# A change to a kernel

A Trainium2 kernel in raw Bass. Each change is traced through the code before it is run; then its result is given, and at the end why.

## The inputs

From the reference program:

~~~python
kernel_name = 'mk_xattn_ffn_d2_seqx_r2_b8a53c'
~~~

The reference program's inputs, by name, type and shape:

~~~text
x: float32 [16, 100, 512]
ctx_1024: float32 [16, 722, 512]
L0_xattn_Wq: float32 [1024, 512]
L0_xattn_bq: float32 [1024]
L0_xattn_Wk: float32 [1024, 512]
L0_xattn_bk: float32 [1024]
L0_xattn_Wv: float32 [1024, 512]
L0_xattn_bv: float32 [1024]
L0_xattn_Wo: float32 [512, 1024]
L0_xattn_bo: float32 [512]
L0_ffn_Wg: float32 [512, 8]
L0_ffn_W1: float32 [8, 512, 2048]
L0_ffn_b1: float32 [8, 2048]
L0_ffn_W2: float32 [8, 2048, 512]
L0_ffn_b2: float32 [8, 512]
L1_xattn_Wq: float32 [512, 512]
L1_xattn_bq: float32 [512]
L1_xattn_Wkv: float32 [512, 1024]
L1_xattn_bkv: float32 [1024]
L1_xattn_Wproj: float32 [512, 512]
L1_xattn_bproj: float32 [512]
L1_ffn_Wr: float32 [512, 8]
L1_ffn_br: float32 [8]
L1_ffn_W1: float32 [8, 512, 512]
L1_ffn_b1: float32 [8, 512]
L1_ffn_W2: float32 [8, 512, 512]
L1_ffn_b2: float32 [8, 512]
~~~

## The kernel

This version passes the check below. Parts that the changes do not touch are left out, as marked.

~~~python
from contextlib import ExitStack
import concourse.bass as bass
from concourse import mybir
import numpy as np
F32 = mybir.dt.float32
F32R = mybir.dt.float32r
F16 = mybir.dt.float16
BF16 = mybir.dt.bfloat16
I32 = mybir.dt.int32
U32 = mybir.dt.uint32
ALU = mybir.AluOpType
ACT = mybir.ActivationFunctionType
AX_X = mybir.AxisListType.X
P = 128
NB = 16
NQ = 100
NT = NB * NQ
NK = 722
D = 512
DC = D // P
KT = 6
KR = 121
NKP = KT * KR
KA = 362
KH = NK // 2
KPAD = 724
TW = 512
TT = TW // P
E = 8
REP = P // E
EPS = 1e-5
SLOT_MAX = 200
ROWS = NT + SLOT_MAX
TABLE_W = D + E
def f32(ap):
    return ap.bitcast(F32)
# ... lines 37 to 46 stand in the diff
        self.eng, self.sem, self.start, self.n = eng, sem, start, 0
    def step(self, ins):
        self.n += 1
        ins.then_inc(self.sem, 1)
    def wait(self):
        self.eng.wait_ge(self.sem, self.start + self.n)
    def link(self, ins):
        self.step(ins)
        self.wait()
def wait_first(eng, sem, value, passed):
    eng.wait_ge(sem, value)
    eng.sem_inc(passed, 1)
class Stage:
    def __init__(self, nc, ctx, tag):
        self.nc, self.ctx, self.tag = nc, ctx, tag
        self.sems = []
        ctx.callback(self.clear)
    def clear(self):
        if self.sems:
            self.nc.clear_and_free_semaphores(self.sems)
            self.nc.all_engine_barrier()
    def sb(self, name, shape, dt):
        return self.ctx.enter_context(self.nc.sbuf_tensor(f"{self.tag}_{name}", shape, dt))
    def ps(self, name, shape, dt=F32):
        return self.ctx.enter_context(self.nc.psum_tensor(f"{self.tag}_{name}", shape, dt))
    def sem(self, name):
        self.sems.append(self.nc.alloc_semaphore(f"{self.tag}_{name}"))
        return self.sems[-1]
def layernorm_stats(nc, dve, chain, x_all, bufs, var_ready, std_ready):
    stats, moments, veps, std, rstd, tmp = bufs
    for b in range(NB):
        ins = nc.vector.bn_stats(stats[:, b, :], x_all[:, b, :])
    chain.link(ins)
    for b in range(NB):
        ins = nc.vector.bn_aggr(moments[:, b, :], stats[:, b, :])
    chain.link(ins)
    nc.vector.tensor_scalar(veps[:], moments[:, :, 1], EPS, None, ALU.add).then_inc(var_ready, 1)
    dve.wait_ge(std_ready, 1)
    chain.link(nc.vector.reciprocal(rstd[:], std[:]))
    chain.link(nc.vector.tensor_tensor(tmp[:], rstd[:], rstd[:], ALU.mult))
    chain.link(nc.vector.tensor_tensor(tmp[:], tmp[:], veps[:], ALU.mult))
    chain.link(nc.vector.tensor_scalar(tmp[:], tmp[:], -0.5, 1.5, ALU.mult, ALU.add))
    chain.link(nc.vector.tensor_tensor(rstd[:], rstd[:], tmp[:], ALU.mult))
def layernorm_buffers(st):
    return (st.sb("stats", [NQ, NB, 6], F32), st.sb("moments", [NQ, NB, 2], F32), st.sb("veps", [NQ, NB], F32),
            st.sb("std", [NQ, NB], F32), st.sb("rstd", [NQ, NB], F32), st.sb("newton", [NQ, NB], F32))
def setup_stage(nc, ident):
    with ExitStack() as ctx:
        st = Stage(nc, ctx, "setup")
# ... lines 96 to 105 left out
def query_stage(nc, tag, ident, x_rows, wq_t, bq_cols, scale, queries):
    T = wq_t.shape[1] // P
    CG = 4
    NG = NB // CG
    with ExitStack() as ctx:
        st = Stage(nc, ctx, tag)
# ... lines 112 to 114 left out
        xt_hi = st.sb("xt_hi", [P, DC, NT], F32R)
        xt_lo = st.sb("xt_lo", [P, DC, NT], F32R)
        w_raw = st.sb("w_raw", [P, DC, T * P], F32)
        w_hi = st.sb("w_hi", [P, DC, T * P], F32R)
        w_lo = st.sb("w_lo", [P, DC, T * P], F32R)
        bias = st.sb("bias", [P, T], F32)
# ... lines 121 to 123 left out
        xp = [st.ps(f"xp{i}", [P, DC, P]) for i in range(2)]
        qp = [st.ps(f"qp{i}", [P, CG * NQ]) for i in range(4)]
# ... lines 126 to 128 left out
        w_hi_done, w_lo_done, bias_done = st.sem("w_hi_done"), st.sem("w_lo_done"), st.sem("bias_done")
        q_done, q_val_done, q_hi_done, q_lo_done = (st.sem(n) for n in ("q_done", "q_val_done", "q_hi_done", "q_lo_done"))
        q_stored = [st.sem(f"q_stored{i}") for i in range(2)]
        with nc.Block() as block:
            @block.sync
            def _(sp):
                sp.dma_start(x_all[:], x_rows.rearrange("(b p) d -> p b d", p=NQ)).then_inc(x_in, 16)
                sp.dma_start(w_raw[:], wq_t.rearrange("(c p) n -> p c n", p=P)).then_inc(w_in, 16)
                sp.dma_start(bias[:], bq_cols).then_inc(b_in, 16)
# ... lines 138 to 144 left out
            def _(pool):
                pool.wait_ge(w_in, 16)
                nc.gpsimd.tensor_copy(w_hi[:], w_raw[:]).then_inc(w_hi_done, 1)
                pool.wait_ge(w_hi_done, 1)
                nc.gpsimd.tensor_tensor(w_lo[:], w_raw[:], f32(w_hi[:]), ALU.subtract).then_inc(w_lo_done, 1)
            @block.vector
            def _(dve):
                def split_low(b):
                    dve.wait_ge(xt_hi_done, b + 1)
                    cols = slice(b * NQ, (b + 1) * NQ)
                    nc.vector.tensor_tensor(xt_lo[:, :, cols], xp[b % 2][:, :, 0:NQ], f32(xt_hi[:, :, cols]),
                                            ALU.subtract).then_inc(xt_lo_done, 1)
# ... lines 157 to 159 left out
                for b in range(NB):
                    nc.vector.tensor_scalar(x_all[:, b, :], x_all[:, b, :], moments[:, b, 0:1], rstd[:, b:b + 1],
                                            ALU.subtract, ALU.mult).then_inc(xn_ready, 1)
# ... lines 163 to 166 left out
                nc.vector.tensor_scalar(bias_s[:], bias[:], scale, None, ALU.mult).then_inc(bias_done, 1)
                with dve.Fori(0, NG) as g:
                    for t in range(T):
# ... lines 170 to 172 left out
                        val = q_val[:, t % 2].rearrange("p (b q) -> p b q", b=CG)
                        nc.vector.tensor_copy(q_out[:, t % 2, :, 0, :], val).then_inc(q_hi_done, 1)
                        dve.wait_ge(q_hi_done, n + 1)
                        nc.vector.tensor_tensor(q_out[:, t % 2, :, 1, :], val, f32(q_out[:, t % 2, :, 0, :]),
                                                ALU.subtract).then_inc(q_lo_done, 1)
            @block.scalar
            def _(act):
                act.wait_ge(var_ready, 1)
                nc.scalar.activation(std[:], veps[:], ACT.Sqrt).then_inc(std_ready, 1)
                for b in range(NB):
                    act.wait_ge(xt_done, b + 1)
                    nc.scalar.activation(xt_hi[:, :, b * NQ:(b + 1) * NQ], xp[b % 2][:, :, 0:NQ],
                                         ACT.Copy).then_inc(xt_hi_done, 1)
                act.wait_ge(bias_done, 1)
                with act.Fori(0, NG) as g:
                    for t in range(T):
                        n = g * T + t
                        act.wait_ge(q_done, n + 1)
                        if t >= 2:
                            act.wait_ge(q_lo_done, n - 1)
                        elif T >= 2:
                            act.wait_ge(q_lo_done, (g * T) * 1 + 0)
                        nc.scalar.activation(q_val[:, t % 2], qp[t % 4][:], ACT.Identity, bias=bias_s[:, t:t + 1],
                                             scale=scale).then_inc(q_val_done, 1)
            @block.tensor
            def _(pe):
                for b in range(NB):
                    pe.wait_ge(xn_ready, b + 1)
                    if b >= 2:
                        pe.wait_ge(xt_lo_done, b - 1)
                    for c in range(DC):
                        last = nc.tensor.transpose(xp[b % 2][:, c, 0:NQ], x_all[:, b, c * P:(c + 1) * P],
                                                   ident[0:NQ, 0:NQ])
                    last.then_inc(xt_done, 1)
                pe.wait_ge(xt_lo_done, NB)
                pe.wait_ge(w_lo_done, 1)
                with pe.Fori(0, NG) as g:
                    cols = bass.ds(g * (CG * NQ), CG * NQ)
                    for t in range(T):
                        if t >= 4:
                            pe.wait_ge(q_val_done, g * T + t - 3)
                        else:
                            pe.wait_ge(q_val_done, g * T)
                        product(nc, qp[t % 4][:], [
                            ((w_hi[:, c, t * P:(t + 1) * P], w_lo[:, c, t * P:(t + 1) * P]),
                             (xt_hi[:, c, cols], xt_lo[:, c, cols])) for c in range(DC)]).then_inc(q_done, 1)
def attention_pass(nc, tag, ident, first_tile, HP, ctx_t, wk_t, wv_t, bk_cols, bv_cols, queries, attended):
    HD = P // HP
# ... lines 221 to 233 stand in the diff
    def slot_count(b, u):
        return (b + 1) * UN + (order.index(u) - 1)
    def unit_count(b, u):
        return slot_count(b - u[3], u)
    def bank_free(b, u):
        n = order.index(u)
        before = [m for m in range(n) if m % BANKS == n % BANKS]
        if before:
            return slot_count(b, order[before[-1]])
        last = [m for m in range(UN) if m % BANKS == n % BANKS][-1]
        return slot_count(b, order[last]) - UN
    with ExitStack() as ctx:
        st = Stage(nc, ctx, tag)
        wk_hi, wk_lo, wv_hi, wv_lo = (st.sb(n, [P, DC, TW], F32R) for n in ("wk_hi", "wk_lo", "wv_hi", "wv_lo"))
        c_raw = st.sb("c_raw", [P, DC, NKP], F32)
        c_hi = st.sb("c_hi", [P, 2, DC, NKP], F32R)
        c_lo = st.sb("c_lo", [P, 2, DC, NKP], F32R)
        k_hi = st.sb("k_hi", [P, TT, KPAD], F32R)
        k_lo = st.sb("k_lo", [P, TT, KPAD], F32R)
        v_hi = st.sb("v_hi", [KR, 2, KT, TW], F32R)
        v_lo = st.sb("v_lo", [KR, 2, KT, TW], F32R)
        q_in = st.sb("q_in", [P, NH, 2, NQ], F32R)
        work = st.sb("work", [P, 4 * TW], F32)
        w_raw = work[:, :].rearrange("p (c n) -> p c n", c=DC)
        probs = work[0:NQ, 0:2 * NKP].rearrange("p (a n) -> p a n", a=2)
        pt_hi = st.sb("pt_hi", [KR, KT, HP, NQ], F32R)
        pt_lo = st.sb("pt_lo", [KR, KT, HP, NQ], F32R)
        o_t = st.sb("o_t", [P, 2, TT, NQ], F32)
        bk = st.sb("bk", [P, TT], F32)
        bv = st.sb("bv", [P, TT], F32)
        neg_max = st.sb("neg_max", [NQ, 2], F32)
# ... lines 265 to 271 stand in the diff
        b_in, zeroed = st.sem("b_in"), st.sem("zeroed")
        ctx_in, ctx_hi_done, ctx_split = st.sem("ctx_in"), st.sem("ctx_hi_done"), st.sem("ctx_split")
        unit_done, unit_hi, unit_lo = st.sem("unit_done"), st.sem("unit_hi"), st.sem("unit_lo")
        q_loaded = [st.sem(f"q_loaded{t}") for t in range(TT)]
        s_done, max_done, exp_done, inv_done, p_done = (st.sem(n) for n in ("s_done", "max_done", "exp_done", "inv_done", "p_done"))
        t_done, t_hi, t_lo = st.sem("t_done"), st.sem("t_hi"), st.sem("t_lo")
        pv_done, o_done = st.sem("pv_done"), st.sem("o_done")
        o_stored = [st.sem(f"o_stored{i}") for i in range(2)]
        passed = st.sem("passed")
        def head(b, k):
            return b * NH + k
        def group(b, t):
# ... lines 284 to 309 stand in the diff
                if s[0] == "turn" and out and out[-1][0] == "scores" and s[2] != out[-1][1]:
                    out.insert(len(out) - 1, s)
                else:
                    out.append(s)
            return out
        def batches(eng, program):
            with eng.Fori(0, NB // 2 - 1) as i:
                program(i * 2, 0, False)
                program(i * 2 + 1, 1, False)
            program(NB - 2, 0, False)
            program(NB - 1, 1, True)
        with nc.Block() as block:
            @block.sync
            def _(sp):
                def load_ctx(b):
                    sp.dma_start(c_raw[:], ctx_t[bass.ds(b, 1)].rearrange("o (c p) k -> p (o c) k", p=P)).then_inc(ctx_in, 16)
                def load_q(b, t):
                    for j in range(HP):
                        rows = slice(j * HD, (j + 1) * HD)
                        sp.dma_start(f32(q_in[rows, t * HP + j]),
                                     queries[rows, bass.ds(b, 1), first_tile + t].rearrange("p o a q -> p (o a) q")
                                     ).then_inc(q_loaded[t], 16)
                sp.dma_start(w_raw, wk_t.rearrange("(c p) n -> p c n", p=P)).then_inc(w_in, 16)
                load_ctx(0)
                sp.dma_start(bk[:], bk_cols).then_inc(b_in, 16)
                sp.dma_start(bv[:], bv_cols).then_inc(b_in, 16)
                sp.wait_ge(zeroed, 1)
                for t in range(TT):
                    load_q(0, t)
                sp.wait_ge(w_hi_done, 1)
                sp.wait_ge(w_lo_done, 1)
                sp.dma_start(w_raw, wv_t.rearrange("(c p) n -> p c n", p=P)).then_inc(w_in, 16)
                sp.wait_ge(ctx_split, 1)
                load_ctx(1)
                def program(b, par, last):
                    if not isinstance(b, int):
                        sp.wait_ge(ctx_split, b + 2)
                        load_ctx(b + 2)
                    if not last:
                        for t in range(TT):
                            sp.wait_ge(s_done, head(b, (t + 1) * HP - 1) + 1)
                            load_q(b + 1, t)
                    sp.wait_ge(o_done, group(b, TT - 1) + 1)
                    sp.dma_start(attended[:, bass.ds(b, 1), first_tile:first_tile + TT].rearrange("p o t q -> p (o t) q"),
                                 o_t[:, par]).then_inc(o_stored[par], 16)
                batches(sp, program)
                for par in range(2):
                    sp.wait_ge(o_stored[par], 16 * NB // 2)
            @block.gpsimd
            def _(pool):
                def split_ctx(b, par):
                    wait_first(pool, ctx_in, b * 16 + 16, passed)
# ... lines 362 to 368 stand in the diff
                        b = i * 2 + par
                        pool.wait_ge(unit_done, slot_count(b - 2, K(3, 1, 0)))
# ... lines 371 to 379 stand in the diff
                    if kind == "k":
                        lo, n = (0, KA) if half == 0 else (KA, NK - KA)
# ... lines 382 to 394 stand in the diff
                pe.wait_ge(ctx_split, 1)
                seen_v = False
                for n, u in enumerate(sorted((u for u in order if u[3]), key=order.index)):
                    if u[0] == "v" and not seen_v:
                        seen_v = True
                        pe.wait_ge(w_hi_done, 2)
                        pe.wait_ge(w_lo_done, 2)
                    free = bank_free(-1, u)
                    unit(-1, u, free if free > 0 else None)
                def program(b, par, last):
                    par_of[0] = par
                    for s in slots(b, par, last):
                        if s[0] == "scores":
                            k = s[1]
                            t = k // HP
                            g = head(b, k)
# ... lines 411 to 420 stand in the diff
                            g = head(s[1], s[2])
                            pe.wait_ge(p_done, g + 1)
                            pe.wait_ge(t_lo, g)
                            for j in range(KT):
                                mm = nc.tensor.transpose(tp[0:KR, j // 3, (j % 3) * NQ:(j % 3 + 1) * NQ],
# ... lines 426 to 435 stand in the diff
                            cols = slice(t * P, (t + 1) * P)
                            pe.wait_ge(t_lo, head(vb, (t + 1) * HP - 1) + 1)
                            if t == 0:
                                pe.wait_ge(unit_lo, unit_count(vb, V(5)))
                            pe.wait_ge(o_done, group(vb, t))
                            product(nc, pv[:, 0:HP * NQ], [
                                ((v_hi[:, vp, j, cols], v_lo[:, vp, j, cols]), (pt_hi[:, j], pt_lo[:, j]))
                                for j in range(KT)]).then_inc(pv_done, 1)
                batches(pe, program)
            @block.scalar
# ... lines 446 to 451 stand in the diff
                def unit(count, u, par):
                    kind, t, half, rel = u
                    act.wait_ge(unit_done, count)
                    if kind == "k":
                        lo, n = (0, KA) if half == 0 else (KA, NK - KA)
                        ins = nc.scalar.activation(k_hi[:, t, lo:lo + n], up[bank_of[u]][:, 0:n], ACT.Identity,
                                                   bias=bk[:, t:t + 1])
                    else:
                        ins = nc.scalar.activation(v_hi[:, (par + rel) % 2, t], up[bank_of[u]][0:KR, :], ACT.Copy)
                    ins.then_inc(unit_hi, 1)
                for u in order:
                    if u[3]:
                        unit(slot_count(-1, u), u, 1)
                def program(b, par, last):
                    steps = list(slots(b, par, last))
                    for s in reorder(steps):
                        if s[0] == "scores":
                            k = s[1]
# ... lines 470 to 476 stand in the diff
                            act.wait_ge(t_done, g + 1)
# ... lines 478 to 484 stand in the diff
            def _(dve):
# ... lines 486 to 494 stand in the diff
                def unit(count, u, par):
                    kind, t, half, rel = u
                    dve.wait_ge(unit_hi, count)
                    if kind == "k":
                        lo, n = (0, KA) if half == 0 else (KA, NK - KA)
                        ins = nc.vector.scalar_tensor_tensor(out=k_lo[:, t, lo:lo + n], in0=up[bank_of[u]][:, 0:n],
                                                             scalar=bk[:, t:t + 1], in1=f32(k_hi[:, t, lo:lo + n]),
                                                             op0=ALU.add, op1=ALU.subtract)
                    else:
                        vp = (par + rel) % 2
                        ins = nc.vector.tensor_tensor(v_lo[:, vp, t], up[bank_of[u]][0:KR, :], f32(v_hi[:, vp, t]),
                                                      ALU.subtract)
                    ins.then_inc(unit_lo, 1)
                for u in order:
                    if u[3]:
                        unit(slot_count(-1, u), u, 1)
                def normalise(b, k):
                    g = head(b, k)
                    dve.wait_ge(exp_done, g + 1)
                    nc.vector.reciprocal(row_inv[:, k % 2:k % 2 + 1], row_sum[:, k % 2:k % 2 + 1]).then_inc(inv_done, 1)
                    dve.wait_ge(inv_done, g + 1)
                    nc.vector.tensor_scalar(probs[:, k % 2, 0:NK], probs[:, k % 2, 0:NK], row_inv[:, k % 2:k % 2 + 1],
                                            None, ALU.mult).then_inc(p_done, 1)
                def program(b, par, last):
                    waiting = None
                    for s in slots(b, par, last):
                        if s[0] == "scores":
# ... lines 522 to 528 stand in the diff
                                normalise(b, k)
                                waiting = None
                        elif s[0] == "turn":
                            g = head(s[1], s[2])
                            dve.wait_ge(t_hi, g + 1)
                            h = s[2] % HP
                            nc.vector.tensor_tensor(pt_lo[:, :, h, :].rearrange("p (a j) q -> p a j q", a=2),
                                                    tp[0:KR, :, 0:3 * NQ].rearrange("p a (j q) -> p a j q", j=3),
                                                    f32(pt_hi[:, :, h, :]).rearrange("p (a j) q -> p a j q", a=2),
                                                    ALU.subtract).then_inc(t_lo, 1)
# ... lines 539 to 547 stand in the diff
                            if t == 0:
                                dve.wait_ge(o_stored[op], pair_of(vb, op) * 16)
                            for j in range(HP):
                                rows = slice(j * HD, (j + 1) * HD)
                                ins = nc.vector.tensor_scalar(o_t[rows, op, t, :], pv[rows, j * NQ:(j + 1) * NQ],
                                                              bv[rows, t:t + 1], None, ALU.add)
                            ins.then_inc(o_done, 1)
                def pair_of(b, par):
                    return pair[0]
                pair = [0]
                with dve.Fori(0, NB // 2 - 1) as i:
                    pair[0] = i
                    program(i * 2, 0, False)
                    program(i * 2 + 1, 1, False)
                pair[0] = NB // 2 - 1
                program(NB - 2, 0, False)
                program(NB - 1, 1, True)
def output_stage(nc, tag, ident, x_rows, wo_t, bo, attended, wg, bg_cols, acc, table, logits_t, logits, gated):
    T = wo_t.shape[0] // P
    CG = 4
    NG = NB // CG
    with ExitStack() as ctx:
        st = Stage(nc, ctx, tag)
        x_all = st.sb("x", [NQ, NB, D], F32)
        ln = layernorm_buffers(st)
        stats, moments, veps, std, rstd, _ = ln
        bo_all = st.sb("bo", [NQ, D], F32)
        zero = st.sb("zero", [NQ, TABLE_W], F32)
        g_raw = st.sb("g_raw", [P, DC, P], F32)
        g_hi = st.sb("g_hi", [P, DC, P], F32R)
        g_lo = st.sb("g_lo", [P, DC, P], F32R)
        bg = st.sb("bg", [P, 1], F32)
        step = st.sem("step")
        x_in, w_in, b_in, o_in = st.sem("x_in"), st.sem("w_in"), st.sem("b_in"), [st.sem(f"o_in{i}") for i in range(2)]
        x_done = st.sem("x_done")
        with ExitStack() as inner:
            it = Stage(nc, inner, tag + "a")
            w_raw = it.sb("w_raw", [P, T, D], F32)
            w_hi = it.sb("w_hi", [P, T, D], F32R)
            w_lo = it.sb("w_lo", [P, T, D], F32R)
            o_raw = it.sb("o_raw", [P, 2, T, NQ], F32)
            o_hi = it.sb("o_hi", [P, 2, T, NQ], F32R)
            o_lo = it.sb("o_lo", [P, 2, T, NQ], F32R)
            yp = [it.ps(f"yp{i}", [P, D]) for i in range(2)]
            w_hi_done, w_lo_done, g_hi_done, g_lo_done = (it.sem(n) for n in ("w_hi_done", "w_lo_done", "g_hi_done", "g_lo_done"))
            o_hi_done, o_lo_done, y_done, x_biased = (it.sem(n) for n in ("o_hi_done", "o_lo_done", "y_done", "x_biased"))
            with nc.Block() as block:
                @block.sync
                def _(sp):
                    sp.dma_start(w_raw[:], wo_t.rearrange("(t p) n -> p t n", p=P)).then_inc(w_in, 16)
# ... lines 598 to 608 left out
                def _(pool):
                    pool.wait_ge(w_in, 16)
                    nc.gpsimd.tensor_copy(w_hi[:], w_raw[:]).then_inc(w_hi_done, 1)
# ... lines 612 to 614 left out
                    nc.gpsimd.tensor_tensor(g_lo[:], g_raw[:], f32(g_hi[:]), ALU.subtract).then_inc(g_lo_done, 1)
                    pool.wait_ge(g_lo_done, 1)
                @block.scalar
                def _(act):
                    with act.Fori(0, NB // 2) as i:
                        for par in range(2):
                            act.wait_ge(o_in[par], i * 16 + 16)
                            act.wait_ge(y_done, i * 2)
                            nc.scalar.activation(o_hi[:, par], o_raw[:, par], ACT.Copy).then_inc(o_hi_done, 1)
                @block.vector
                def _(dve):
                    nc.vector.memset(zero[:], 0.0)
                    dve.wait_ge(w_hi_done, 1)
                    nc.vector.tensor_tensor(w_lo[:], w_raw[:], f32(w_hi[:]), ALU.subtract).then_inc(w_lo_done, 1)
# ... lines 629 to 638 left out
                    with dve.Fori(0, NB // 2) as i:
                        for par in range(2):
# ... lines 641 to 643 left out
                            nc.vector.tensor_tensor(o_lo[:, par], o_raw[:, par], f32(o_hi[:, par]),
                                                    ALU.subtract).then_inc(o_lo_done, 1)
# ... lines 646 to 649 left out
                def _(pe):
                    pe.wait_ge(w_hi_done, 1)
                    pe.wait_ge(w_lo_done, 1)
                    with pe.Fori(0, NB // 2) as i:
                        for par in range(2):
# ... lines 655 to 657 left out
                            product(nc, yp[par][0:NQ, :], [
                                ((o_hi[:, par, t], o_lo[:, par, t]), (w_hi[:, t], w_lo[:, t])) for t in range(T)
                            ]).then_inc(y_done, 1)
        with ExitStack() as inner:
            it = Stage(nc, inner, tag + "b")
            xn = it.sb("xn", [NQ, NB, D], F32)
            xt_hi = it.sb("xt_hi", [P, DC, NT], F32R)
            xt_lo = it.sb("xt_lo", [P, DC, NT], F32R)
            xp = [it.ps(f"xp{i}", [P, DC, P]) for i in range(2)]
            lp = [it.ps(f"lp{i}", [P, CG * NQ]) for i in range(2)]
            tp = it.ps("tp", [P, NB, E])
# ... lines 669 to 679 left out
            with nc.Block() as block:
# ... lines 681 to 695 left out
                def _(dve):
                    chain = Chain(dve, step)
                    layernorm_stats(nc, dve, chain, x_all, ln, var_ready, std_ready)
                    def split_low(b):
                        dve.wait_ge(xt_hi_done, b + 1)
                        cols = slice(b * NQ, (b + 1) * NQ)
                        nc.vector.tensor_tensor(xt_lo[:, :, cols], xp[b % 2][:, :, 0:NQ], f32(xt_hi[:, :, cols]),
                                                ALU.subtract).then_inc(xt_lo_done, 1)
                    for b in range(NB):
                        nc.vector.tensor_scalar(xn[:, b, :], x_all[:, b, :], moments[:, b, 0:1], rstd[:, b:b + 1],
                                                ALU.subtract, ALU.mult).then_inc(xn_ready, 1)
# ... lines 707 to 719 left out
                    if gated:
                        dve.wait_ge(lt_copied, 1)
                        chain.link(nc.vector.tensor_reduce(top[:], logits[:], AX_X, ALU.max))
                        nc.vector.tensor_tensor(soft[:], logits[:], top[:, :].unsqueeze(2).broadcast_to([NQ, NB, E]),
                                                ALU.subtract).then_inc(shifted, 1)
# ... lines 725 to 732 left out
                def _(act):
                    act.wait_ge(var_ready, 1)
                    nc.scalar.activation(std[:], veps[:], ACT.Sqrt).then_inc(std_ready, 1)
                    for b in range(NB):
                        act.wait_ge(xt_done, b + 1)
                        nc.scalar.activation(xt_hi[:, :, b * NQ:(b + 1) * NQ], xp[b % 2][:, :, 0:NQ],
                                             ACT.Copy).then_inc(xt_hi_done, 1)
                    if gated:
                        act.wait_ge(shifted, 1)
                        nc.scalar.activation(soft[:], soft[:], ACT.Exp).then_inc(soft_ready, 1)
# ... lines 743 to 746 left out
                def _(pe):
                    for b in range(NB):
# ... lines 749 to 751 left out
                        for c in range(DC):
# ... lines 753 to 755 left out
                    for g in range(NG):
# ... lines 757 to 760 left out
                        product(nc, lp[g % 2][:], [((g_hi[:, c], g_lo[:, c]), (xt_hi[:, c, cols], xt_lo[:, c, cols]))
                                                   for c in range(DC)]).then_inc(l_done, 1)
# ... lines 763 to 766 left out
def route_stage(nc, tag, ident, logits_t, logits, choose, slots, capacity, slot_rows):
    NS = slots // NQ
    EXP_ONES = 0x7F800000
    with ExitStack() as ctx:
        st = Stage(nc, ctx, tag)
# ... lines 772 to 779 left out
        count_ps = st.ps("count_ps", [P, NB, E])
        rows_ps = st.ps("rows_ps", [P, E * NS, 2])
# ... lines 782 to 788 left out
        if choose == "tokens":
# ... lines 790 to 793 left out
            part = st.sb("part", [P, 8], I32)
# ... lines 795 to 800 left out
            cut = st.sb("cut", [P, 2 * E], F32)
# ... lines 802 to 805 left out
            sum_ps = st.ps("sum_ps", [P, 8])
            cut_ps = st.ps("cut_ps", [P, 2 * E])
# ... lines 808 to 821 left out
        def search(dve, chain):
# ... lines 823 to 828 left out
            for j in range(8):
                ins = nc.vector.tensor_scalar(part[:, j:j + 1], lane[:], 28 - 4 * j, None, ALU.logical_shift_left)
# ... lines 831 to 843 left out
            for j in range(8):
                chain.link(nc.vector.tensor_tensor(cand[:, 0:1], prefix[:], part[:, j:j + 1], ALU.bitwise_or))
# ... lines 846 to 874 left out
        with nc.Block() as block:
# ... lines 876 to 897 left out
            def _(dve):
# ... lines 899 to 923 left out
                ps = rows_ps[0:NQ].rearrange("p (e s) c -> p e s c", e=E)
                dm = dummy[:, :].unsqueeze(1).broadcast_to([NQ, E, NS])
                chain.link(nc.vector.tensor_tensor(tmp2[:], ps[:, :, :, 1], dm, ALU.mult))
                chain.link(nc.vector.tensor_tensor(tmp3[:], dm, tmp2[:], ALU.subtract))
                chain.link(nc.vector.tensor_tensor(tmp2[:], ps[:, :, :, 0], tmp3[:], ALU.add))
# ... lines 929 to 950 left out
def ffn_stage(nc, tag, ident, table, acc, slot_rows, w1, b1_cols, w2, b2, slots, act_func):
    NS = slots // NQ
    FF = w1.shape[2]
    FQ = 4
    NQD = FF // (FQ * P)
    FT = FQ * NQD
    with ExitStack() as ctx:
        st = Stage(nc, ctx, tag)
        w1_raw = st.sb("w1_raw", [P, 2, DC, FQ * P], F32)
        w2_raw = st.sb("w2_raw", [P, 2, FQ, D], F32)
        w1_hi, w1_lo = st.sb("w1_hi", [P, 2, DC, FQ * P], F32R), st.sb("w1_lo", [P, 2, DC, FQ * P], F32R)
# ... lines 962 to 966 left out
        xe_hi = st.sb("xe_hi", [P, 2, DC, slots], F32R)
        xe_lo = st.sb("xe_lo", [P, 2, DC, slots], F32R)
# ... lines 969 to 972 left out
        yp = [st.ps(f"yp{s}", [P, D]) for s in range(NS)]
        hp = [st.ps(f"hp{i}", [P, slots]) for i in range(2)]
        xp = [st.ps(f"xp{i}", [P, DC, P]) for i in range(2)]
# ... lines 976 to 991 left out
        with nc.Block() as block:
# ... lines 993 to 1017 left out
            def _(pool):
# ... lines 1019 to 1026 left out
                def w2_low(n, par):
                    pool.wait_ge(w2_hi_d, n + 1)
                    nc.gpsimd.tensor_tensor(w2_lo[:, par], w2_raw[:, par], f32(w2_hi[:, par]), ALU.subtract).then_inc(w2_lo_d, 1)
# ... lines 1030 to 1045 left out
            def _(act):
                def x_high(e, par):
                    for s in range(NS):
                        act.wait_ge(x_turned, e * NS + s + 1)
                        nc.scalar.activation(xe_hi[:, par, :, s * NQ:(s + 1) * NQ], xp[s % 2][:, :, 0:NQ],
                                             ACT.Copy).then_inc(x_hi, 1)
                def w_high(par, uses):
                    act.wait_ge(w_in[par], uses * 32)
                    nc.scalar.activation(w1_hi[:, par], w1_raw[:, par], ACT.Copy).then_inc(w1_hi_d, 1)
                    nc.scalar.activation(w2_hi[:, par], w2_raw[:, par], ACT.Copy).then_inc(w2_hi_d, 1)
# ... lines 1056 to 1058 left out
                def program(e, ep, i, last):
                    for q in range(NQD):
                        u = ep * NQD + q
                        for f in range(FQ):
                            m = (e * NQD + q) * FQ + f
                            act.wait_ge(h_done, m + 1)
                            nc.scalar.activation(h_val[:, f % 2], hp[f % 2][:], act_func,
                                                 bias=b1[:, bass.ds(m, 1)]).then_inc(h_val_d, 1)
# ... lines 1067 to 1072 left out
            def _(dve):
                def x_low(e, par):
                    for s in range(NS):
                        dve.wait_ge(x_hi, e * NS + s + 1)
                        cols = slice(s * NQ, (s + 1) * NQ)
                        nc.vector.tensor_tensor(xe_lo[:, par, :, cols], xp[s % 2][:, :, 0:NQ], f32(xe_hi[:, par, :, cols]),
                                                ALU.subtract).then_inc(x_lo, 1)
                def w1_low(n, par):
                    dve.wait_ge(w1_hi_d, n + 1)
                    nc.vector.tensor_tensor(w1_lo[:, par], w1_raw[:, par], f32(w1_hi[:, par]), ALU.subtract).then_inc(w1_lo_d, 1)
                w1_low(0, 0)
                x_low(0, 0)
                def program(e, ep, i, last):
                    for q in range(NQD):
                        for f in range(FQ):
# ... lines 1088 to 1091 left out
                            nc.vector.tensor_tensor(h_lo[:, f % 2], h_val[:, f % 2], f32(h_hi[:, f % 2]),
                                                    ALU.subtract).then_inc(h_lo_d, 1)
# ... lines 1094 to 1108 left out
            def _(pe):
                def turn(e, par, gathers):
                    pe.wait_ge(gathered[par], gathers * (16 * NS))
                    for s in range(NS):
                        pe.wait_ge(x_lo, e * NS + max(s - 1, 0))
                        for c in range(DC):
# ... lines 1115 to 1117 left out
                turn(0, 0, 1)
                def program(e, ep, i, last):
                    def second(q, f):
                        m = (e * NQD + q) * FQ + f
                        par = (ep * NQD + q) % 2
                        first, final = q == 0 and f == 0, q == NQD - 1 and f == FQ - 1
# ... lines 1124 to 1126 left out
                        for s in range(NS):
                            if first:
# ... lines 1129 to 1131 left out
                            for k, (w, mv) in enumerate(ops):
                                mm = nc.tensor.matmul(yp[s][0:NQ, :], w, mv, start=(first and k == 0), stop=(final and k == 2))
                            if final:
# ... lines 1135 to 1137 left out
                    for q in range(NQD):
                        par = (ep * NQD + q) % 2
                        pe.wait_ge(w1_lo_d, e * NQD + q + 1)
                        for f in range(FQ):
                            cols = slice(f * P, (f + 1) * P)
                            product(nc, hp[f % 2][:], [
                                ((w1_hi[:, par, c, cols], w1_lo[:, par, c, cols]), (xe_hi[:, ep, c], xe_lo[:, ep, c]))
                                for c in range(DC)]).then_inc(h_done, 1)
# ... lines 1146 to 1148 left out
                        if q == NQD // 2 and ahead(ep, last):
                            turn(e + 1, 1 - ep, i + 1 + ep)
                    second(*before)
                experts(pe, program)
def final_stage(nc, acc, out_rows):
    with ExitStack() as ctx:
        st = Stage(nc, ctx, "final")
# ... lines 1156 to 1161 left out
def two_layers_kernel(nc, a, out):
    scratch = lambda name, shape, dt=F32: nc.dram_tensor(name, shape, dt).ap()
    with ExitStack() as ctx:
# ... lines 1165 to 1171 left out
        for layer in layers:
            n = layer["n"]
            T = layer["inner"] // P
# ... lines 1175 to 1234 left out
~~~

## The check

Each version is built for the chip and then run in the instruction-level simulator with its race detector on. The run must end, and the outputs must be finite and agree with the reference within bounds. A version can fail by a data race, a semaphore race, a deadlock, NaN or inf, wrong values, a read of memory that it has not written, or a refusal by the build. The simulator fills memory that was never written with NaN and refuses most reads of bytes that still belong to an earlier tile.

## Change 1, to the kernel above

~~~diff
--- before.py
+++ after.py
@@ -37,10 +37,10 @@
 def three_passes(hi_lo_w, hi_lo_m):
     (w_hi, w_lo), (m_hi, m_lo) = hi_lo_w, hi_lo_m
     return [(w_lo, m_hi), (w_hi, m_lo), (w_hi, m_hi)]
-def product(nc, out, chunks):
+def product(nc, out, chunks, first=True, final=True):
     todo = [p for c in chunks for p in three_passes(*c)]
     for n, (w, m) in enumerate(todo):
-        last = nc.tensor.matmul(out, w, m, start=(n == 0), stop=(n == len(todo) - 1))
+        last = nc.tensor.matmul(out, w, m, start=(first and n == 0), stop=(final and n == len(todo) - 1))
     return last
 class Chain:
     def __init__(self, eng, sem, start=0):
@@ -221,13 +221,16 @@
     NH = TT * HP
     K = lambda t, h, rel: ("k", t, h, rel)
     V = lambda j: ("v", j, 0, 1)
+    TURN = "turn"
     if NH == 8:
         plan = [[K(3, 0, 0), K(3, 1, 0)], [V(0)], [K(0, 0, 1), K(0, 1, 1)], [V(1), V(2)],
-                [K(1, 0, 1), K(1, 1, 1)], [V(3)], [K(2, 0, 1), K(2, 1, 1)], [V(4), V(5)]]
+                [K(1, 0, 1), K(1, 1, 1)], [V(3)], [K(2, 0, 1), K(2, 1, 1)], [V(4), TURN, V(5)]]
     else:
-        plan = [[K(3, 0, 0)], [K(3, 1, 0)], [V(0)], [V(1)], [K(0, 0, 1)], [K(0, 1, 1)], [V(2)], [],
-                [K(1, 0, 1)], [K(1, 1, 1)], [V(3)], [V(4)], [K(2, 0, 1)], [K(2, 1, 1)], [], [V(5)]]
-    order = [u for slot in plan for u in slot]
+        plan = [[K(3, 0, 0)], [K(3, 1, 0)], [V(0)], [("a", V(1))],
+                [K(0, 0, 1)], [K(0, 1, 1)], [("b", V(1)), ("a", V(2))], [("b", V(2))],
+                [K(1, 0, 1)], [K(1, 1, 1)], [V(3)], [("a", V(4))],
+                [K(2, 0, 1)], [K(2, 1, 1)], [("b", V(4))], [("a", V(5)), TURN, ("b", V(5))]]
+    order = [u[1] if u[0] == "b" else u for slot in plan for u in slot if u != TURN and u[0] != "a"]
     UN = len(order)
     BANKS = 3
     bank_of = {u: n % BANKS for n, u in enumerate(order)}
@@ -265,7 +268,8 @@
         row_sum = st.sb("row_sum", [NQ, 2], F32)
         row_inv = st.sb("row_inv", [NQ, 2], F32)
         sc = st.ps("sc", [P, 2, 512])
-        up = [st.ps(f"up{i}", [P, 512]) for i in range(BANKS)]
+        up_all = st.ps("up", [P, BANKS, 512])
+        up = [up_all[:, i] for i in range(BANKS)]
         tp = st.ps("tp", [P, 2, 512])
         pv = st.ps("pv", [P, 512])
         w_in, w_hi_done, w_lo_done = st.sem("w_in"), st.sem("w_hi_done"), st.sem("w_lo_done")
@@ -284,26 +288,27 @@
             return b * TT + t
         def slots(b, par, last):
             for k in range(NH):
-                units = [u for u in plan[k] if not (last and u[3])]
                 tail = par == 1 and k == NH - 1
                 yield ("scores", k)
                 if k > 0:
                     yield ("turn", b, k - 1)
                 elif par == 1:
                     yield ("turn", b - 1, NH - 1)
-                if tail and len(units) > 1:
-                    yield ("unit", units[0])
-                    units = units[1:]
-                elif not tail:
-                    for u in units:
-                        yield ("unit", u)
+                for u in plan[k]:
+                    if u == TURN:
+                        if tail:
+                            yield ("turn", b, NH - 1)
+                    elif u[0] in "ab":
+                        if not (last and u[1][3]):
+                            yield ("unit", u[1], u[0])
+                    elif not (last and u[3]):
+                        yield ("unit", u, "ab")
                 if k % HP == 0 and (k > 0 or par == 1):
                     yield ("values", b if k else b - 1, (k // HP - 1) % TT)
                 if tail:
-                    for u in units:
-                        yield ("unit", u)
-                    yield ("turn", b, NH - 1)
                     yield ("values", b, TT - 1)
+        def scores_at(k, last):
+            return up_all[:, 0:2] if last and k % 2 else sc
         def reorder(steps):
             out = []
             for s in steps:
@@ -362,7 +367,6 @@
                     nc.gpsimd.tensor_copy(c_hi[:, par], c_raw[:]).then_inc(ctx_hi_done, 1)
                     pool.wait_ge(ctx_hi_done, b + 1)
                     nc.gpsimd.tensor_tensor(c_lo[:, par], c_raw[:], f32(c_hi[:, par]), ALU.subtract).then_inc(ctx_split, 1)
-                split_ctx(0, 0)
                 split_ctx(1, 1)
                 with pool.Fori(1, NB // 2) as i:
                     for par in range(2):
@@ -371,9 +375,10 @@
                         split_ctx(b, par)
             @block.tensor
             def _(pe):
-                def unit(b, u, wait_bank=None):
+                def unit(b, u, wait_bank=None, part="ab"):
                     kind, t, half, rel = u
                     par = (par_of[0] + rel) % 2
+                    chunks = {"ab": range(DC), "a": range(DC // 2), "b": range(DC // 2, DC)}[part]
                     if wait_bank is not None:
                         pe.wait_ge(unit_lo, wait_bank)
                     out = up[bank_of[u]]
@@ -382,13 +387,14 @@
                         w = slice(t * P, (t + 1) * P)
                         last = product(nc, out[:, 0:n], [
                             ((wk_hi[:, c, w], wk_lo[:, c, w]), (c_hi[:, par, c, lo:lo + n], c_lo[:, par, c, lo:lo + n]))
-                            for c in range(DC)])
+                            for c in chunks])
                     else:
                         r = slice(t * KR, (t + 1) * KR)
                         last = product(nc, out[0:KR, :], [
                             ((c_hi[:, par, c, r], c_lo[:, par, c, r]), (wv_hi[:, c, :], wv_lo[:, c, :]))
-                            for c in range(DC)])
-                    last.then_inc(unit_done, 1)
+                            for c in chunks], first="a" in part, final="b" in part)
+                    if "b" in part:
+                        last.then_inc(unit_done, 1)
                 par_of = [1]
                 pe.wait_ge(w_hi_done, 1)
                 pe.wait_ge(w_lo_done, 1)
@@ -411,10 +417,13 @@
                             if k % HP == 0:
                                 pe.wait_ge(q_loaded[t], (b + 1) * 16 * HP)
                                 pe.wait_ge(unit_lo, unit_count(b, K(t, 1, 0 if t == 3 else 1)))
-                            pe.wait_ge(exp_done, g)
+                            if last and k == 1:
+                                pe.wait_ge(unit_lo, slot_count(b, K(3, 1, 0)))
+                            else:
+                                pe.wait_ge(exp_done, g - 1 if last and k > 1 else g)
                             for half in range(2):
                                 keys = slice(half * KH, half * KH + KA)
-                                last_mm = product(nc, sc[0:NQ, half, 0:KA], [
+                                last_mm = product(nc, scores_at(k, last)[0:NQ, half, 0:KA], [
                                     ((q_in[:, k, 0], q_in[:, k, 1]), (k_hi[:, t, keys], k_lo[:, t, keys]))])
                             last_mm.then_inc(s_done, 1)
                         elif s[0] == "turn":
@@ -426,10 +435,10 @@
                                                          probs[:, s[2] % 2, j * KR:(j + 1) * KR], ident[0:NQ, 0:NQ])
                             mm.then_inc(t_done, 1)
                         elif s[0] == "unit":
-                            u = s[1]
+                            u, part = s[1:]
                             if u[0] == "v" and u[1] == 0 or u == K(0, 0, 1):
                                 pe.wait_ge(ctx_split, b + 2)
-                            unit(b, u, bank_free(b, u))
+                            unit(b, u, bank_free(b, u) if "a" in part else None, part)
                         else:
                             _, vb, t = s
                             vp = par if vb is b else 1 - par
@@ -446,6 +455,8 @@
             def _(act):
                 act.wait_ge(w_in, 16)
                 nc.scalar.activation(wk_hi[:], w_raw, ACT.Copy).then_inc(w_hi_done, 1)
+                act.wait_ge(ctx_in, 16)
+                nc.scalar.activation(c_hi[:, 0], c_raw[:], ACT.Copy).then_inc(ctx_hi_done, 1)
                 act.wait_ge(w_in, 32)
                 nc.scalar.activation(wv_hi[:], w_raw, ACT.Copy).then_inc(w_hi_done, 1)
                 act.wait_ge(b_in, 32)
@@ -470,7 +481,7 @@
                             g = head(b, k)
                             act.wait_ge(max_done, g + 1)
                             nc.scalar.activation(probs[:, k % 2, 0:NK].rearrange("p (a n) -> p a n", a=2),
-                                                 sc[0:NQ, :, 0:KH], ACT.Exp, bias=neg_max[:, k % 2:k % 2 + 1],
+                                                 scores_at(k, last)[0:NQ, :, 0:KH], ACT.Exp, bias=neg_max[:, k % 2:k % 2 + 1],
                                                  accum_out=row_sum[:, k % 2:k % 2 + 1]).then_inc(exp_done, 1)
                         elif s[0] == "turn":
                             g = head(s[1], s[2])
@@ -478,7 +489,7 @@
                             nc.scalar.activation(pt_hi[:, :, s[2] % HP, :].rearrange("p (a j) q -> p a j q", a=2),
                                                  tp[0:KR, :, 0:3 * NQ].rearrange("p a (j q) -> p a j q", j=3),
                                                  ACT.Copy).then_inc(t_hi, 1)
-                        elif s[0] == "unit":
+                        elif s[0] == "unit" and "b" in s[2]:
                             unit(slot_count(b, s[1]), s[1], par)
                 batches(act, program)
             @block.vector
@@ -486,9 +497,12 @@
                 nc.vector.memset(f32(q_in[:]), 0.0)
                 nc.vector.memset(f32(k_hi[:, :, NK:KPAD]), 0.0)
                 nc.vector.memset(f32(k_lo[:, :, NK:KPAD]), 0.0).then_inc(zeroed, 1)
-                for n, (hi, lo) in enumerate(((wk_hi, wk_lo), (wv_hi, wv_lo))):
-                    dve.wait_ge(w_hi_done, n + 1)
-                    nc.vector.tensor_tensor(lo[:], w_raw, f32(hi[:]), ALU.subtract).then_inc(w_lo_done, 1)
+                dve.wait_ge(w_hi_done, 1)
+                nc.vector.tensor_tensor(wk_lo[:], w_raw, f32(wk_hi[:]), ALU.subtract).then_inc(w_lo_done, 1)
+                dve.wait_ge(ctx_hi_done, 1)
+                nc.vector.tensor_tensor(c_lo[:, 0], c_raw[:], f32(c_hi[:, 0]), ALU.subtract).then_inc(ctx_split, 1)
+                dve.wait_ge(w_hi_done, 2)
+                nc.vector.tensor_tensor(wv_lo[:], w_raw, f32(wv_hi[:]), ALU.subtract).then_inc(w_lo_done, 1)
                 dve.wait_ge(w_lo_done, 2)
                 nc.vector.memset(probs[:, :, NK:NKP], 0.0).then_inc(zeroed, 1)
                 dve.wait_ge(b_in, 32)
@@ -522,7 +536,7 @@
                             k = s[1]
                             g = head(b, k)
                             dve.wait_ge(s_done, g + 1)
-                            nc.vector.tensor_reduce(neg_max[:, k % 2:k % 2 + 1], sc[0:NQ, :, 0:KH],
+                            nc.vector.tensor_reduce(neg_max[:, k % 2:k % 2 + 1], scores_at(k, last)[0:NQ, :, 0:KH],
                                                     mybir.AxisListType.XY, ALU.max, negate=True).then_inc(max_done, 1)
                             waiting = k
                             if k == 0 and par == 0:
@@ -539,9 +553,9 @@
                             if waiting is not None:
                                 normalise(b, waiting)
                                 waiting = None
-                        elif s[0] == "unit":
+                        elif s[0] == "unit" and "b" in s[2]:
                             unit(slot_count(b, s[1]), s[1], par)
-                        else:
+                        elif s[0] == "values":
                             _, vb, t = s
                             op = par if vb is b else 1 - par
                             dve.wait_ge(pv_done, group(vb, t) + 1)
~~~

### Trace

1. Hunks in order.
 - `product` gains `first`/`final`, gating `start`/`stop`.
 - `plan` gains TURN markers and, in the `else` branch, ("a", V) and ("b", V) halves. `order` drops TURN and "a" and unwraps "b".
 - The three `up{i}` PSUM tensors become one `up_all` [P, 3, 512], and `up` is a list of its banks.
 - `slots` yields units with a part and places the tail turn by TURN. `scores_at` sends odd heads of the last batch to `up_all[:, 0:2]`.
 - Pool loses `split_ctx(0, 0)`. Act gains the copy to `c_hi[:, 0]`, DVE the subtract to `c_lo[:, 0]`.
 - PE `unit` gains `part`. PE's wait before scores changes when `last`.
 - Act's Exp and DVE's max read `scores_at`. Act and DVE handle a unit only on "b". DVE's `else` becomes "values".

2. PSUM space: sc takes 2 banks, up_all 3, tp 2, pv 1, which is 8 as before. Slices `up[i][:, 0:n]` and `up[i][0:KR, :]` each lie in one 2 KiB bank, and a score half `[0:NQ, half, 0:362]` is 1448 bytes inside one bank. The one-bank rule holds for every matmul.

3. Who makes context 0? Act waits `ctx_in` 16, copies, and raises `ctx_hi_done` to 1. DVE waits for 1, writes `c_lo[:, 0]`, and raises `ctx_split` to 1. SP issues `load_ctx(1)` only after `sp.wait_ge(ctx_split, 1)`, so `c_raw` is overwritten after both readers. Pool's `split_ctx(1, 1)` waits `ctx_in` 32, reachable only through that load, so its increment to `ctx_hi_done` 2 cannot come before Act's. No wait can be met by the wrong increment.

4. Start-up loop? SP loads w_raw and context 0 before it waits for `zeroed`. Act goes wk_hi, c_hi, then `w_in` 32, which SP issues after `w_hi_done` 1 and `w_lo_done` 1. DVE's wk_lo supplies the latter before it waits for `ctx_hi_done`. No cycle. DVE's two SBUF inputs `c_raw` and `c_hi` both start at partition 0, so the quadrant hazard does not arise.

5. The order list. Both branches now give K300, K310, V0, K001, K011, V1, V2, K101, K111, V3, K201, K211, V4, V5, with UN = 14 and banks equal to index mod 3. Counts: for b = -1 V0 is 1 and V5 is 12; for b = 0 K300 is 13 and K310 is 14. The last-batch skip keeps only K300 and K310.

6. Can a half-finished accumulation be disturbed? In the `else` plan V1 (bank 2) opens in slot 3 and closes in slot 6. K001 (bank 0) and K011 (bank 1) run between. V4 (bank 0) opens in slot 11 and closes in slot 14, with K201 in bank 1 and K211 in bank 2 between. V5 (bank 1) has only a turn, which writes tp. The Trainium skill's PSUM page says `first_mm` clears bits only in its own bank, so the open sums survive. The "a" halves wait `bank_free`; for V1 that is V0's `unit_lo`, issued earlier on PE. The "b" half alone increments `unit_done`, and Act and DVE follow "b". This part holds.

7. The tail turn. With NH 8 and par 1, k = 7: PE issues scores 7, turn 6, V4, turn 7, V5, values. DVE's turn 6 runs `normalise(b, 7)`, which gives the p_done that turn 7 awaits. In the last batch Act's steps are scores 7, turn 6, turn 7; `reorder` moves turn 6 ahead of scores 7, and turn 7 stays since `s[2] != out[-1][1]` is false. Consistent.

8. Early scores in the last batch, b = 15. For k > 1 the wait is `exp_done >= g - 1`, which is head k - 2 plus 1, the previous user of the same PSUM pair. For k = 2 that is head 0's Exp, and sc is free. Is `probs[:, k % 2]` safe? Act does turn k - 1 before Exp k, and its `t_done` wait covers PE's read of probs for k - 2. `neg_max[k % 2]` is rewritten only after scores k, hence after Exp k - 2. These are ordered.

9. The k = 1 wait: `pe.wait_ge(unit_lo, slot_count(b, K(3, 1, 0)))`. Where does PE issue K(3,1,0) in this batch? `slots` yields ("scores", k) first, then the turn, then `plan[k]`.
 - NH 8: `plan[0]` holds K300 and K310. Both are issued in slot 0, before scores 1. `slot_count(15, K310)` = 16*14 + 0 = 224. DVE raises `unit_lo` to 224 in its slot 0, after `normalise(15, 0)`. The wait closes, and banks 0 and 1 are then free.
 - NH 16 (the `else` branch): `plan[0] = [K(3, 0, 0)]`, `plan[1] = [K(3, 1, 0)]`. PE's last-batch order is scores 0, turn (14, 15), K300, values, then scores 1 with its wait for 224, then turn 0, then K310.

10. Follow NH 16 at scores 1. `unit_lo` had reached 222 through batch 14's V5 (15*14 + 12). K300 makes it 223. The increment to 224 is DVE's for K310, which waits `unit_hi` 224, which Act gives after `unit_done` 224, which PE gives after issuing K310. PE stands at the wait before K310 on its own in-order queue. Nothing else increments `unit_lo` in the last batch, as every rel = 1 unit is skipped. So PE waits for its own later instruction, and Act and DVE stop behind it at scores 1.

11. Could the `else` branch be dead? HP comes from the caller, whose lines are left out, so the head sizes of the two layers are not visible. The `else` branch is a 16-slot plan, so NH 16, HP 4, HD 32 is what it serves. This change reworks it with halves and its own TURN, which speaks for at least one layer using it. If only NH 8 is called, steps 2 to 9 leave no fault found.

12. Remaining reads: `values` at t = 0 waits for `unit_lo` of V5, still last in `order`. K writes keep their slots relative to the heads that read them. Pool's wait on K(3,1,0) of b - 2 still follows every unit reading that context.

13. Weighing: the split accumulation, the moved context split and the score banks are ordered for both plans. The single fault is the k = 1 wait under the 16-head plan, which is certain on every schedule whenever that plan runs and comes before any value could be wrong. The doubt is only whether a layer has 16 heads per pass. The forecast is a deadlock in the last batch.

Verdict before the run: it deadlocks (chance of passing: 20 in 100).

### Result

The version deadlocked.

~~~text
DeadlockException: Deadlock detected!
simulate(): machine quiescent with 41 timeline(s) still parked — deadlock:
  core 0 I-12236: parked on SemWait { wait: SyncWait { sync_type: semaphore, id: 124, ant_name: Some("a10_o_done"), wait_mode: sem_ge_imm, wait_value: Some(64), wait_reg: None }, receive_overhead_ns: 0 }
  core 0 I-14182: parked on SemWait { wait: SyncWait { sync_type: semaphore, id: 110, ant_name: Some("a10_unit_lo"), wait_mode: sem_ge_imm, wait_value: Some(224), wait_reg: None }, receive_overhead_ns: 29 }
  core 0 I-14965: parked on SemWait { wait: SyncWait { sync_type: semaphore, id: 120, ant_name: Some("a10_t_done"), wait_mode: sem_ge_imm, wait_value: Some(241), wait_reg: None }, receive_overhead_ns: 8 }
[cut]
~~~

## Trying a fix

Steps 9 and 10 found it: a10_unit_lo at 224 is PE's wait before scores 1; a10_t_done at 241 is Act's for head 240; a10_o_done at 64 is SP's. K(3, 1, 0) must precede scores 1, so it moves into plan slot 0.

~~~diff
--- before.py
+++ after.py
@@ -227,5 +227,5 @@
                 [K(1, 0, 1), K(1, 1, 1)], [V(3)], [K(2, 0, 1), K(2, 1, 1)], [V(4), TURN, V(5)]]
     else:
-        plan = [[K(3, 0, 0)], [K(3, 1, 0)], [V(0)], [("a", V(1))],
+        plan = [[K(3, 0, 0), K(3, 1, 0)], [], [V(0)], [("a", V(1))],
                 [K(0, 0, 1)], [K(0, 1, 1)], [("b", V(1)), ("a", V(2))], [("b", V(2))],
                 [K(1, 0, 1)], [K(1, 1, 1)], [V(3)], [("a", V(4))],
~~~

PE now issues K(3, 1, 0) before scores 1, so DVE can raise unit_lo to 224. The plan keeps 16 slots, and order, banks and counts stay the same. In earlier batches the unit waits for V(5), which DVE handles in the preceding batch, and it still follows the old heads of tile 3. The remaining risk is a fault in the last batch's later heads that the deadlock hid. Chance of passing: 90 in 100.

The patched version passed the check.

The run confirms that the forecast order of waits closes, and the check found no second fault; the patched version was not run on a chip. The patch cures the fault. It gives up a little spacing: with 16 heads, both K units now stand between scores 0 and scores 1 in every batch, and `plan[1]` is empty. Starting the second score pair at head 3 could mend it too, leaving the plan alone.

## Why change 1 failed

The rule comes from the code: an engine's program runs in order, so a wait must not need an instruction placed later on that same queue. Before the change, each score waited on `exp_done` of the head before it, and no score wait looked to a unit of its own slot or a later one.

A chip would hang too (not run): the Trainium skill's hang page names unsatisfiable semaphore waits, and its TensorE page lets only LDWEIGHTS move ahead.

The trace in hindsight. The forecast was right, by the real cause: steps 9 and 10 decided it, with 222, 223 and 224 all recounted correct. Step 10 is false in "Act and DVE stop behind it at scores 1" as to Act: `reorder` puts turn (15, 0) before scores 1, so Act parks there on `t_done` 241, as I-14965 shows. Step 11 rested on left-out lines for the head count and guessed that the 16-head plan is used. The 241 settles that, since 15*16 + 1 is 241 and eight heads would give 121. The patched version keeps the split accumulation and the moved context split, which agrees with steps 3 and 6. The trace named no second fault, and the passing run showed none.

To carry over. When a wait is added at a fixed loop index and needs work that the same engine issues at a place set by a table, check for every variant of the table that the engine issues that work before the wait.
